# A change to a kernel

A Trainium2 kernel in raw Bass. Each change is traced through the code before it is run; then its result is given, and at the end why.

## The inputs

From the reference program:

~~~python
kernel_name = 'mk_early_fusion_d1_tok_img512_r4_da2184'
~~~

The reference program's inputs, by name, type and shape:

~~~text
x: float32 [16, 3, 224, 224]
txt: float32 [16, 128, 128]
L0_tok_W: float32 [128, 2352]
L0_tok_b: float32 [128]
L0_tok_class_token: float32 [1, 128]
L0_tok_pos_embed: float32 [65, 128]
L0_attn_Wqk: float32 [128, 256]
L0_attn_bqk: float32 [256]
L0_attn_lepe_w: float32 [128, 1, 3]
L0_attn_lepe_b: float32 [128]
L0_ffn_gate_w: float32 [8, 128]
L0_ffn_biases: float32 [8]
L0_ffn_w1: float32 [8, 128, 256]
L0_ffn_w3: float32 [8, 128, 256]
L0_ffn_w2: float32 [8, 256, 128]
L0_ffn_sw1: float32 [128, 256]
L0_ffn_sw3: float32 [128, 256]
L0_ffn_sw2: float32 [256, 128]
~~~

## The kernel

This version passes the check below. Parts that the changes do not touch are left out, as marked.

~~~python
import numpy as np
import concourse.bass as bass
from concourse import mybir
from contextlib import ExitStack
F32 = mybir.dt.float32
F32R = mybir.dt.float32r
BF16 = mybir.dt.bfloat16
I32 = mybir.dt.int32
U32 = mybir.dt.uint32
ALU = mybir.AluOpType
ACT = mybir.ActivationFunctionType
AX = mybir.AxisListType
P = 128
B, CH, IMG, GRID = 16, 3, 224, 8
PATCH = IMG // GRID
IN_D = CH * PATCH * PATCH
KB = IN_D // P
KR = IN_D - KB * P
D = 128
NP_, NT = GRID * GRID, 128
SEQ = 1 + NP_ + NT
NTOK = B * SEQ
H, HD = 8, 16
G = B // 2
LN_EPS, Z_EPS = 1e-5, 1e-6
E, HID = 8, 256
J = 3 * G + 1
CLS = J - 1
NID = J * P
CAP = 3328
TILES = (2 * NTOK - E) // P + E
ROW = D + 1
BIG = 1 << 20
U = 8
SLOTS = 2
# ... lines 36 to 38 left out
C_ID, C_TRI, C_MASK = 0, P, 2 * P
C_COS = 3 * P
C_SIN = C_COS + 2 * HD
C_CHOICE = C_SIN + 2 * HD
C_RANK = C_CHOICE + E
C_BASE = C_RANK + E
C_ONES = C_BASE + E
C_IOTA = C_ONES + E
# ... lines 47 to 50 left out
NCONST = C_BUF + U
# ... lines 52 to 80 left out
def build(nc, patches, txt, w_tok, cls, pos, wqk, bqk, small, gate_b,
          w1, w3, w2, sw1, sw3, sw2, consts, dests, out):
    xs_dram = nc.dram_tensor("xs_dram", [E * CAP + P, ROW], F32).ap()
    y_dram = nc.dram_tensor("y_dram", [2 * NID, D], F32).ap()
    ctx = ExitStack()
    with ctx:
        def sb(name, shape, dt=F32):
            return ctx.enter_context(nc.sbuf_tensor(name, shape, dt))
        def pb(name):
            return ctx.enter_context(nc.psum_tensor(name, [P, 512], F32))
        def sem(name):
            return ctx.enter_context(nc.semaphore(name))
        def sems(name, n):
            return [sem(f"{name}{i}") for i in range(n)]
        cst = sb("cst", [P, NCONST])
        ident, mask = cst[:, C_ID:C_ID + P], cst[:, C_MASK:C_MASK + P]
        dest_sb = sb("dest_sb", [P, 2 * J + 1], I32)
        wt = sb("wt", [P, KB, D])
        wt_rest = sb("wt_rest", [KR + 1, D])
        cols = sb("cols", [P, 4 + E])
        gate_sb = cols[:, 4:4 + E]
        posb = sb("posb", [P, D])
# ... lines 103 to 120 left out
        xp = [xp_both[:, i] for i in range(2)]
        xr = [sb(f"xr{i}", [KR + 16, P]) for i in range(2)]
        hrow = sb("hrow", [P, J, D])
# ... lines 124 to 126 left out
        rs1, rs2 = sb("rs1", [P, J]), sb("rs2", [P, J])
        nm1, nm2 = sb("nm1", [P, J]), sb("nm2", [P, J])
# ... lines 129 to 142 left out
        s_col = sb("s_col", [P, B])
# ... lines 144 to 149 left out
        bank = [pb(f"bank{i}") for i in range(8)]
        GATE_AT, PLACE_AT, TOTAL_AT = 400, 440, 480
        sc = sb("sc", [P, J, E])
        scb = sb("scb", [P, J, E])
        mx8 = sb("mx8", [P, J, 8])
        ix8 = sb("ix8", [P, J, 8], U32)
# ... lines 156 to 161 left out
        swap, keep = sb("swap", [P, J]), sb("keep", [P, J])
        part = sb("part", [P, 2, 2, J])
# ... lines 164 to 177 stand in the diff
        ge, gn = (att[:, 3 + i].rearrange("p t c -> p (t c)")[:, 0:TILES * E].rearrange("p (t e) -> p t e", e=E)
# ... lines 179 to 193 stand in the diff
        w13_l = w13_flat.bitcast(F32R)
# ... lines 195 to 199 left out
        y_rows = xd[:].rearrange("p j k r -> p (j k r)")[:, 0:2 * J * D].rearrange("p (k j d) -> p k j d", k=2, d=D)
        YC = 6
        CHUNKS = [(a, min(a + YC, J)) for a in range(0, J, YC)]
        first_loaded = sems("first_loaded", len(FIRST))
        s_cst, s_wtok, s_cls, s_pos, s_wqk, s_bq, s_cols, s_ids, s_wexp = (
            sem(n) for n in ("s_cst", "s_wtok", "s_cls", "s_pos", "s_wqk", "s_bq", "s_cols", "s_ids", "s_wexp"))
        x_loaded, txt_loaded = sems("x_loaded", 2), sems("txt_loaded", 3)
        ones_set, turns_set, pad_set, ids_ready = sem("ones_set"), sem("turns_set"), sem("pad_set"), sem("ids_ready")
        chain = sem("chain")
# ... lines 209 to 213 left out
        tok_done, hp_done = sem("tok_done"), sem("hp_done")
# ... lines 215 to 227 left out
        lc_done, tap_done, hl_done, s_done = sem("lc_done"), sem("tap_done"), sem("hl_done"), sem("s_done")
        sr_done, h2_done = sem("sr_done"), sem("h2_done")
        bs2, st2_done, lv2_done, rs2_done, nm2_done, x2_done = (
# ... lines 231 to 238 stand in the diff
        wh_done, wl_done, xh_done = sem("wh_done"), sem("wl_done"), sem("xh_done")
        xs_loaded = sems("xs_loaded", U)
        tx_done, xsT_done, up_done, silu_done, hm_done, th_done, hmT_done, dn_done, ys_done = (
            sems(n, SLOTS) for n in ("tx_done", "xsT_done", "up_done", "silu_done", "hm_done", "th_done",
                                     "hmT_done", "dn_done", "ys_done"))
        y_sent = sems("y_sent", U)
        y_loaded = [sems(f"y_loaded{k}_", len(CHUNKS)) for k in range(2)]
        scaled, fin_first, fin_done, out_sent = sem("scaled"), sem("fin_first"), sem("fin_done"), sem("out_sent")
        block = ctx.enter_context(nc.Block())
        def after(eng, s, value):
            if not isinstance(value, int) or value > 0:
                eng.wait_ge(s, value)
        def tiles_of(g):
            return list(range(3 * g, 3 * g + 3)) + ([CLS] if g == G - 1 else [])
        def rows_of(j):
            return B if j == CLS else P
# ... lines 255 to 259 left out
            return ap.rearrange("p (t b) -> p t b", b=2)[:, :, b]
# ... lines 261 to 266 stand in the diff
        def slot(u, back):
# ... lines 268 to 296 left out
        def _(sp):
# ... lines 298 to 300 left out
            for i, (a, b) in enumerate(FIRST):
                sp.dma_start(wt[:, a:b, :], w_of_block[:, a:b, :]).then_inc(first_loaded[i], 16)
                sp.dma_start(xp[0][:, a:b, :], patches_of(0)[:, a:b, :]).then_inc(first_loaded[i], 16)
            sp.dma_start(wt_rest[:], w_tok[KB * P:IN_D + 1, :]).then_inc(s_wtok, 16)
# ... lines 305 to 310 stand in the diff
                sp.dma_start(xp[p], patches_of(g)).then_inc(x_loaded[p], 16)
                sp.dma_start(xr[p][0:KR, :], patches[g * IN_D + KB * P:(g + 1) * IN_D, :]).then_inc(x_loaded[p], 16)
# ... lines 313 to 317 left out
                if g == 2:
                    sp.dma_start(sw13[:, 0:HID], sw1[:, :]).then_inc(s_wexp, 16)
                    sp.dma_start(sw13[:, HID:2 * HID], sw3[:, :]).then_inc(s_wexp, 16)
                    sp.dma_start(sw2_sb[:], sw2.rearrange("(k q) d -> q k d", q=P)).then_inc(s_wexp, 16)
# ... lines 322 to 354 stand in the diff
                                 y_dram[k * NID + a * P:k * NID + a * P + rows * (b - a), :].rearrange(
# ... lines 356 to 362 stand in the diff
            sp.wait_ge(out_sent, 16 * sum(len(out_views(c)) for c in range(len(CHUNKS))))
        @block.scalar
        def _(act):
            A = nc.scalar.activation
# ... lines 367 to 377 left out
            def inverse_log(g):
                act.wait_ge(den_done, g + 1)
                A(zl[:], bank[0 if g == G - 1 else 5][:, 0:2 * SEQ], ACT.Ln, bias=Z_EPS).then_inc(zl_done, 1)
            def inverse(g):
                act.wait_ge(zl_done, g + 1)
                after(act, ot_done, g)
                A(zr[:], zl[:], ACT.Exp, scale=-1.0).then_inc(zr_done, 1)
            def columns2(g):
                act.wait_ge(x2_turned, g + 1)
                nc.scalar.copy(x2T[:, 3 * P * g:3 * P * g + 3 * P], bank[6][:, 0:3 * P]).then_inc(x2T_done, 1)
# ... lines 388 to 391 left out
            def scores(g):
                act.wait_ge(gate_done, g + 1)
                nc.scalar.copy(sc[:, 3 * g:3 * g + 3, :], bank[6][:, GATE_AT:GATE_AT + 3 * E].rearrange(
                    "p (j e) -> p j e", e=E)).then_inc(sc_done, 1)
            def exps_most(g):
                act.wait_ge(qka_done, g + 1)
                after(act, ftb_done, g)
                A(ex[:, 0:2, :], bank[0][:].rearrange("p (t c) -> p t c", t=2), ACT.Exp, bias=-1.0).then_inc(exa_done, 1)
            def exps_rest(g):
                act.wait_ge(qkb_done, g + 1)
                A(ex[:, 2, :], bank[1][:, 0:2 * D], ACT.Exp, bias=-1.0).then_inc(exb_done, 1)
            def centre_tap(g):
                act.wait_ge(xT_done, g + 1)
                after(act, s_done, g - 1)
                A(hl[g % 2][:], xT[g % 2][:], ACT.Identity, bias=cols[:, 3:4], scale=cols[:, 1:2]).then_inc(lc_done, 1)
            def queries(g):
                act.wait_ge(qT_done, g + 1)
                after(act, num_done, g)
                nc.scalar.copy(qq[:, 0, 1:SEQ, :].rearrange("p t b -> p (t b)"), bank[2][:, 0:2 * (SEQ - 1)]).then_inc(qc_done, 1)
            def turned_queries(g):
                act.wait_ge(qrT_done, g + 1)
                after(act, num_done, g)
                nc.scalar.copy(qq[:, 1, 1:SEQ, :].rearrange("p t b -> p (t b)"), bank[3][:, 0:2 * (SEQ - 1)]).then_inc(qrc_done, 1)
# ... lines 415 to 431 left out
            def key_sums(g):
                act.wait_ge(kst_done, g + 1)
                for b in range(2):
                    last = A(ksm[:, b, :], mask, ACT.Copy, scale=kst[:, b:b + 1])
                last.then_inc(ksm_done, 1)
# ... lines 437 to 471 left out
            A(ex_c[:], bank[1][0:B, 0:2 * D], ACT.Exp, bias=-1.0).then_inc(cls_act, 1)
            act.wait_ge(s_cols, 32)
# ... lines 474 to 480 stand in the diff
                        nc.scalar.copy(qq[:, k, 0, :], bank[6][:, 32:34]).then_inc(cls_act, 1)
# ... lines 482 to 492 stand in the diff
                    exps_rest(i)
# ... lines 494 to 500 left out
                if i >= 1:
# ... lines 502 to 510 stand in the diff
                    rstd1(i + 1)
# ... lines 512 to 522 left out
            def shared_silu(c, m):
                n = shared_cols(c)[1]
# ... lines 525 to 537 stand in the diff
                last = A(lv2[0:rows, at], mv2[0:rows, at, 1], ACT.Ln, bias=LN_EPS)
            last.then_inc(lv2_done, 1)
            act.wait_ge(lv2_done, G)
            for rows, at in last_tiles:
                last = A(rs2[0:rows, at], lv2[0:rows, at], ACT.Exp, scale=-0.5)
# ... lines 543 to 569 stand in the diff
            sent_reg = act.alloc_register("sent")
            act.reg_mov(sent_reg, 0)
            def gate(n, u):
                at, q = slot(u, 0), u % 2
                act.wait_ge(up_done[at], turns(n, u, 0))
                after(act, hm_done[slot(u, 2)], turns(n, u, 2))
                A(hs[q][:], bank[2 + q][:, 0:HID], ACT.Silu).then_inc(silu_done[at], 1)
# ... lines 577 to 591 left out
            def act_step(n, u):
# ... lines 593 to 596 left out
                if exists(n, u, 2):
# ... lines 598 to 608 stand in the diff
            shared_silu(EARLY, 1)
            shared_silu(EARLY + 1, 0)
            second_results(0)
# ... lines 612 to 620 stand in the diff
        @block.gpsimd
# ... lines 622 to 628 stand in the diff
                    src = cst[:, at + HD * min(t, 1):at + HD * min(t, 1) + HD]
                    nc.gpsimd.tensor_copy(table[:, t, :].rearrange("p (h d) -> p h d", d=HD),
                                          src.rearrange("p (h d) -> p h d", h=1).broadcast_to([P, 2 * H, HD])
# ... lines 632 to 645 stand in the diff
                    rows = rows_of(j)
# ... lines 647 to 665 left out
        def _(dve):
            V = nc.vector
            steps = [0]
            def then(ins):
                steps[0] += 1
                ins.then_inc(chain, 1)
                dve.wait_ge(chain, steps[0])
# ... lines 673 to 687 left out
            def mean_texts(turn, first, end):
                dve.wait_ge(rsx_done, turn)
                V.scalar_tensor_tensor(out=texts_of(nm1, first, end), in0=texts_of(mv1[:, :, 0], first, end), scalar=-1.0,
# ... lines 691 to 697 stand in the diff
            def mean1(g):
                dve.wait_ge(rs1_done, g + 1)
                less_mean(nm1, mv1, rs1, P, slice(3 * g, 3 * g + 1)).then_inc(nm1_done, 1)
            def mean2(g):
                dve.wait_ge(rs2_done, g + 1)
                less_mean(nm2, mv2, rs2, P, slice(3 * g, 3 * g + 3)).then_inc(nm2_done, 1)
# ... lines 704 to 709 left out
            def elu_rest(g):
                dve.wait_ge(exb_done, g + 1)
                V.scalar_tensor_tensor(out=ft[:, 2, :], in0=ex[:, 2, :], scalar=1.0, in1=bank[1][:, 0:2 * D],
                                       op0=ALU.min, op1=ALU.max).then_inc(ftb_done, 1)
# ... lines 714 to 720 left out
            def turn(g):
                dve.wait_ge(cs_done, g + 1)
                after(dve, kv_done, g)
                after(dve, qrT_done, g)
                V.tensor_tensor(rr[:], cc[:], ss[:], ALU.add).then_inc(rr_done, 1)
# ... lines 726 to 735 left out
            def tap_before(g):
                x, y, n = xT[g % 2], hl[g % 2], 2 * (SEQ - 1)
                dve.wait_ge(lc_done, g + 1)
                V.scalar_tensor_tensor(out=y[:, 2:2 + n], in0=x[:, 0:n], scalar=cols[:, 0:1], in1=y[:, 2:2 + n],
                                       op0=ALU.mult, op1=ALU.add).then_inc(tap_done, 1)
            def tap_behind(g):
                x, y, n = xT[g % 2], hl[g % 2], 2 * (SEQ - 1)
                dve.wait_ge(tap_done, g + 1)
                V.scalar_tensor_tensor(out=y[:, 0:n], in0=x[:, 2:2 + n], scalar=cols[:, 2:3], in1=y[:, 0:n],
                                       op0=ALU.mult, op1=ALU.add).then_inc(hl_done, 1)
            def attended(g):
                dve.wait_ge(zr_done, g + 1)
                dve.wait_ge(num_done, g + 1)
                V.tensor_tensor(ot[:], bank[4][:, 0:2 * SEQ], zr[:], ALU.mult).then_inc(ot_done, 1)
            def mixed(g):
                dve.wait_ge(ot_done, g + 1)
                dve.wait_ge(hl_done, g + 1)
                V.tensor_tensor(s_all[:, g, :], ot[:], hl[g % 2][:], ALU.add).then_inc(s_done, 1)
            def second_rows(g):
                dve.wait_ge(sr_done, g + 1)
                at = slice(3 * g, 3 * g + 3)
                V.tensor_tensor(hrow[:, at, :], bank[3][:, 0:3 * D].rearrange("p (t d) -> p t d", t=3), hrow[:, at, :],
                                ALU.add).then_inc(h2_done, 1)
# ... lines 759 to 764 stand in the diff
                dve.wait_ge(sc_done, g + 1)
                then(V.tensor_tensor(scb[:, a:b, :], sc[:, a:b, :],
# ... lines 767 to 772 stand in the diff
                then(last)
# ... lines 774 to 835 left out
            dve.wait_ge(s_cols, 32)
# ... lines 837 to 843 stand in the diff
                    tap_behind(i - 1)
# ... lines 845 to 882 left out
            def shared_add(c):
# ... lines 884 to 887 left out
                else:
                    V.tensor_tensor(hrow[0:B, CLS, :], bank[3][0:B, 0:D], hrow[0:B, CLS, :], ALU.add).then_inc(sh_add, 1)
            def remainder_w13(e):
# ... lines 891 to 989 stand in the diff
                    dve.wait_ge(sg_done, 1)
# ... lines 991 to 1034 left out
            def first_results(c):
# ... lines 1036 to 1038 left out
                for j in range(a, b):
                    last = V.scalar_tensor_tensor(
                        out=hrow[0:rows, j, :], in0=y_rows[0:rows, 0, j, :], scalar=weight[0:rows, 0, j:j + 1],
                        in1=hrow[0:rows, j, :], op0=ALU.mult, op1=ALU.add)
# ... lines 1043 to 1053 stand in the diff
            shared_mul(EARLY, 0)
# ... lines 1055 to 1057 left out
            shared_add(EARLY)
# ... lines 1059 to 1069 stand in the diff
            first_results(4)
            for c in range(2, len(CHUNKS)):
                all_results(c)
        @block.tensor
        def _(pe):
            M, T = nc.tensor.matmul, nc.tensor.transpose
# ... lines 1076 to 1092 stand in the diff
                after(pe, qc_done, g)
# ... lines 1094 to 1103 left out
            def project_rest(g):
                after(pe, ftb_done, g)
                project_tile(bank[1][:, 0:2 * D], text_cols(xT[g % 2], 2 + P, 1)).then_inc(qkb_done, 1)
            def mixed_rows(g):
                pe.wait_ge(s_done, g + 1)
                pe.wait_ge(qrc_done, g + 1)
# ... lines 1110 to 1119 stand in the diff
                    last = T(text_cols(ps, P, b), src[:, 1 + b, 0:D], ident)
                return last
            def turn_queries(g):
# ... lines 1123 to 1129 left out
                             start=(t == 0), stop=(t == 2))
# ... lines 1131 to 1136 stand in the diff
                pe.wait_ge(xm_done, g + 1)
# ... lines 1138 to 1143 left out
            def attend(g):
# ... lines 1145 to 1153 left out
                for b in range(2):
# ... lines 1155 to 1161 stand in the diff
                    last = T(bank[6][:, P * t:P * t + rows], xd[0:rows, j, 0, 0:D], ident[0:rows, 0:rows])
                last.then_inc(x2_turned, 1)
            def gate(g):
# ... lines 1165 to 1198 left out
            for i in range(2):
                last = T(bank[6][:, 32 * (1 + i):32 * (1 + i) + B], ft_c[:, D * i:D * i + D], ident[0:B, 0:B])
# ... lines 1201 to 1225 stand in the diff
                if i >= 2:
# ... lines 1227 to 1245 left out
            def shared_down(c):
# ... lines 1247 to 1251 left out
                for t in range(max(n // P, 1)):
                    rows = min(n, P)
                    for m in range(2):
# ... lines 1255 to 1287 stand in the diff
                if u >= back:
# ... lines 1289 to 1384 left out
~~~

## The check

Each version is built for the chip and then run in the instruction-level simulator with its race detector on. The run must end, and the outputs must be finite and agree with the reference within bounds. A version can fail by a data race, a semaphore race, a deadlock, NaN or inf, wrong values, a read of memory that it has not written, or a refusal by the build. The simulator fills memory that was never written with NaN and refuses most reads of bytes that still belong to an earlier tile.

## Change 1, to the kernel above

~~~diff
--- before.py
+++ after.py
@@ -164,14 +164,11 @@
         by_slot = sb("by_slot", [P, 2, J])
         t_n = sb("t_n", [P, 2, U])
         tab_n = sb("tab_n", [P, 2, U], I32)
-        eq, wk, pick_u = (sb(n, [P, J, E]) for n in ("eq", "wk", "pick_u"))
-        top = sb("top", [P, 2, J])
-        rk = sb("rk", [P, J])
         mx = sb("mx", [P, J])
         sg = sb("sg", [P, 2, J])
         weight = sb("weight", [P, 2, J])
-        n_e = sb("n_e", [P, E])
-        tn = sb("tn", [P, E])
+        t_w = sb("t_w", [P, E])
+        raw8 = sb("raw8", [P, J, 8])
         ti = sb("ti", [P, 2, E], I32)
         tf = sb("tf", [P, E])
         te = sb("te", [P, E])
@@ -179,15 +176,15 @@
                   for i in range(2))
         t_e = sb("t_e", [P, TILES])
         t_s = sb("t_s", [P, TILES])
-        t_r = sb("t_r", [P, 2, TILES])
+        t_r = sb("t_r", [P, TILES])
         tab_e = sb("tab_e", [P, TILES], I32)
         tab_r = sb("tab_r", [P, TILES], I32)
-        tab_p = sb("tab_p", [P, E], I32)
         xd = sb("xd", [P, J, 2, ROW])
-        pad = sb("pad", [P, ROW])
         sh_s = [sb(f"sh_s{m}", [P, 3 * P]) for m in range(2)]
         sh_h = [sb(f"sh_h{m}", [P, 3 * P]) for m in range(2)]
-        xs = [sb(f"xs{u}", [P, ROW]) for u in range(U)]
+        xs_all = sb("xs_all", [P, U, ROW])
+        xs = [xs_all[:, u] for u in range(U)]
+        pad = xs_all[:, 0:3]
         xsT_h = [sb(f"xsT_h{u}", [P, P], F32R) for u in range(2)]
         xsT_l = [sb(f"xsT_l{u}", [P, P], F32R) for u in range(2)]
         w13_flat = w13[:].rearrange("p e h -> p (e h)")
@@ -231,8 +228,8 @@
             sem(n) for n in ("bs2", "st2_done", "lv2_done", "rs2_done", "nm2_done", "x2_done"))
         x2_turned, x2T_done, gate_done, sc_done = (sem(n) for n in ("x2_turned", "x2T_done", "gate_done", "sc_done"))
         both_done, place_done, pr_done, pos_done = (sem(n) for n in ("both_done", "place_done", "pr_done", "pos_done"))
-        total_ready, twice_done = sem("total_ready"), sem("twice_done")
-        scattered, padded, tab_done, ends_done = sem("scattered"), sem("padded"), sem("tab_done"), sem("ends_done")
+        raw_done, twice_done = sem("raw_done"), sem("twice_done")
+        scattered, padded, tab_done = sem("scattered"), sem("padded"), sem("tab_done")
         top_done, sg_done, weight_done, slots_done = sem("top_done"), sem("sg_done"), sem("weight_done"), sem("slots_done")
         sh_up, sh_act, sh_mul, sh_down, sh_add = (
             sem(n) for n in ("sh_up", "sh_act", "sh_mul", "sh_down", "sh_add"))
@@ -261,6 +258,9 @@
         def up_banks(c, m):
             return [(5, 7), (2, 1), (4, 0)][(2 * c + m + (1 if c >= EARLY else 0)) % 3]
         SH = G + 1
+        def weighed_by_act(c):
+            a, b = CHUNKS[c]
+            return a if a == CLS else (a + b) // 2 if b == CLS else b
         EARLY = 6
         def shared_cols(c):
             return (384 * c, 384) if c < G else (CLS * P, B)
@@ -305,6 +305,15 @@
             sp.wait_ge(ones_set, 2)
             sp.dma_start(xr[0][0:KR, :], patches[KB * P:IN_D, :]).then_inc(s_wtok, 16)
             sp.dma_start(hrow[:, 4:6, :], txt[2:4].rearrange("b t d -> t b d")).then_inc(txt_loaded[1], 16)
+            def blank(k):
+                n = min(3 * P, CAP - 3 * P * k) // P
+                if k == 0:
+                    sp.wait_ge(pad_set, 2)
+                after(sp, padded, 16 * k)
+                rows = xs_dram[0:E * CAP, :].rearrange("(e c) r -> e c r", e=E)[:, 3 * P * k:3 * P * k + n * P, :]
+                sp.dma_start(rows.rearrange("e (p t) r -> p e (t r)", t=n),
+                             pad[:, 0:n, :].rearrange("p (o t) r -> p o (t r)", o=1).broadcast_to([P, E, n * ROW])
+                             ).then_inc(padded, 16)
             for g in range(1, G):
                 p = g % 2
                 after(sp, tok_done, g - 1)
@@ -322,33 +331,36 @@
                     sp.dma_start(w13[:, :, 0:HID], w1.rearrange("e d h -> d e h")).then_inc(s_wexp, 16)
                     sp.dma_start(w13[:, :, HID:2 * HID], w3.rearrange("e d h -> d e h")).then_inc(s_wexp, 16)
                     sp.dma_start(w2_sb[:], w2.rearrange("e (k q) d -> q e k d", q=P)).then_inc(s_wexp, 16)
-            sp.wait_ge(pad_set, 2)
-            sp.dma_start(xs_dram[E * CAP:, :], pad[:]).then_inc(padded, 16)
-            sp.wait_ge(ends_done, 1)
-            for row in [sp.value_load(tab_p[0:1, e:e + 1], min_val=0, max_val=E * CAP - P) for e in range(E // 2)]:
-                sp.dma_start(xs_dram[bass.ds(row, P), :], pad[:]).then_inc(padded, 16)
+                if g >= 3:
+                    blank(g - 3)
+            for k in range(G - 3, G + 1):
+                blank(k)
+            sp.wait_ge(padded, 16 * (G + 1))
+            sp.dma_start(xs_dram[E * CAP:, :], pad[:, 0, :]).then_inc(padded, 16)
             sp.wait_ge(tab_done, 1)
+            rows = [sp.value_load(tab_r[0:1, u:u + 1], min_val=0, max_val=E * CAP) for u in range(U)]
+            sp.wait_ge(padded, 16 * (G + 2))
             sp.wait_ge(scattered, 16 * 2 * J)
-            sp.wait_ge(padded, 16 * (E + 1))
+            for u in range(U):
+                sp.dma_start(xs[u], xs_dram[bass.ds(rows[u], P), :]).then_inc(xs_loaded[u], 16)
+            sp.wait_ge(tab_done, 3)
+            needed = [[sp.value_load(tab_n[0:1, k, u:u + 1], min_val=16, max_val=16 * (TILES // U)) for u in range(U)]
+                      for k in range(2)]
             used = [sp.alloc_register(f"used{k}") for k in range(U // SLOTS)]
-            def load_tiles(n, first=False):
+            def load_tiles(n):
                 for u in range(U):
                     row = sp.value_load(tab_r[0:1, bass.ds(U * n + u, 1)], min_val=0, max_val=E * CAP)
-                    if not first:
-                        sp.wait_ge(hm_done[u % SLOTS], used[u // SLOTS])
-                    sp.dma_start(xs[u][:], xs_dram[bass.ds(row, P), :]).then_inc(xs_loaded[u], 16)
-            load_tiles(0, first=True)
+                    sp.wait_ge(hm_done[u % SLOTS], used[u // SLOTS])
+                    sp.dma_start(xs[u], xs_dram[bass.ds(row, P), :]).then_inc(xs_loaded[u], 16)
             for k in range(U // SLOTS):
                 sp.reg_mov(used[k], k + 1)
             with sp.Fori(1, TILES // U) as n:
                 load_tiles(sp.snap(n))
                 for k in range(U // SLOTS):
                     sp.reg_add(used[k], used[k], U // SLOTS)
-            sp.wait_ge(tab_done, 2)
             for k in range(2):
-                needed = [sp.value_load(tab_n[0:1, k, u:u + 1], min_val=16, max_val=16 * (TILES // U)) for u in range(U)]
                 for u in range(U):
-                    sp.wait_ge(y_sent[u], needed[u])
+                    sp.wait_ge(y_sent[u], needed[k][u])
                 for c, (a, b) in enumerate(CHUNKS):
                     rows = rows_of(a)
                     sp.dma_start(y_rows[0:rows, k, a:b, :],
@@ -356,7 +368,7 @@
                                      "(j q) d -> q j d", q=rows)).then_inc(y_loaded[k][c], 16)
             for c in range(len(CHUNKS)):
                 sp.wait_ge(fin_done, c + 1)
-                for dst, src in out_views(c)[0::2]:
+                for dst, src in out_views(c)[0::(1 if c < 2 else 2)]:
                     sp.dma_start(dst, src).then_inc(out_sent, 16)
             for u in range(U):
                 sp.wait_ge(y_sent[u], 16 * (TILES // U))
@@ -474,7 +486,7 @@
             def round_w13(e):
                 part = slice(e * 2 * HID, (e + 1) * 2 * HID)
                 nc.scalar.copy(w13_h[:, part], w13_flat[:, part]).then_inc(wh_done, 1)
-            for i in range(-1, G):
+            for i in range(-1, G - 1):
                 if i == 0:
                     act.wait_ge(cls_pe, C_QKT)
                     for k in range(2):
@@ -482,11 +494,6 @@
                     nc.scalar.copy(kc[:], bank[6][:, 64:65]).then_inc(cls_act, 1)
                 if i >= 1:
                     inverse(i - 1)
-                if i == G - 1:
-                    act.wait_ge(s_wexp, 96)
-                    act.wait_ge(tok_done, G)
-                    for e in range(E // 2):
-                        round_w13(e)
                 if i >= 0:
                     exps_most(i)
                     by_turns(i)
@@ -502,9 +509,6 @@
                     norm2(i - 1)
                 if i >= 0:
                     queries(i)
-                if i == G - 1:
-                    for e in range(E // 2, E):
-                        round_w13(e)
                 if i >= 1:
                     columns2(i - 1)
                 if i + 1 < G:
@@ -525,13 +529,32 @@
                 act.wait_ge(sh_up, 2 * c + m + 1)
                 after(act, sh_mul, 2 * c - 1 + m)
                 A(sh_s[m][:, 0:n], bank[up_banks(c, m)[0]][:, 0:n], ACT.Silu).then_inc(sh_act, 1)
+            act.wait_ge(s_wexp, 96)
+            act.wait_ge(tok_done, G)
+            inverse(G - 2)
+            exps_most(G - 1)
+            exps_rest(G - 1)
+            round_w13(0)
+            centre_tap(G - 1)
+            by_turns(G - 1)
+            queries(G - 1)
+            round_w13(1)
+            round_w13(2)
+            round_w13(3)
+            key_sums(G - 1)
+            rstd2(G - 2)
+            turned_queries(G - 1)
+            inverse_log(G - 1)
             inverse(G - 1)
             act.preload_act_table(ACT.Silu)
+            norm2(G - 2)
+            shared_silu(0, 0)
             act.wait_ge(s_done, G)
             nc.scalar.copy(s_col[:].rearrange("p (g b) -> p g b", b=2), s_all[:, :, 0:2]).then_inc(s_done, 1)
-            shared_silu(0, 0)
+            columns2(G - 2)
             shared_silu(0, 1)
             act.preload_act_table_set("natural_log_exp_and_others")
+            scores(G - 2)
             act.wait_ge(st2_done, G + 1)
             last_tiles = [(P, slice(3 * (G - 1), CLS)), (B, slice(CLS, J))]
             for rows, at in last_tiles:
@@ -543,27 +566,31 @@
             last.then_inc(rs2_done, 1)
             act.preload_act_table(ACT.Silu)
             shared_silu(1, 0)
+            shared_silu(1, 1)
+            act.wait_ge(nm2_done, G)
+            A(xd[:, CLS - 1, 0, 0:D], hrow[:, CLS - 1, :], ACT.Identity, bias=nm2[:, CLS - 1:CLS],
+              scale=rs2[:, CLS - 1:CLS]).then_inc(x2_done, 1)
+            shared_silu(2, 0)
             act.wait_ge(x2_turned, G)
             nc.scalar.copy(x2T[:, 3 * P * (G - 1):3 * P * (G - 1) + 3 * P + B], bank[6][:, 0:3 * P + B]).then_inc(x2T_done, 1)
+            shared_silu(2, 1)
+            act.wait_ge(gate_done, G)
+            nc.scalar.copy(sc[:, 3 * (G - 1):CLS, :], bank[6][:, GATE_AT:GATE_AT + 3 * E].rearrange("p (j e) -> p j e", e=E))
+            nc.scalar.copy(sc[0:B, CLS, :], bank[6][0:B, GATE_AT + 3 * E:GATE_AT + 4 * E]).then_inc(sc_done, 1)
+            act.wait_ge(x2_done, G + 1)
             for j in tiles_of(G - 1):
                 rows = rows_of(j)
                 nc.scalar.copy(xd[0:rows, j, 1, 0:D], xd[0:rows, j, 0, 0:D]).then_inc(twice_done, 1)
-            shared_silu(1, 1)
-            act.wait_ge(gate_done, G)
-            nc.scalar.copy(sc[:, 3 * (G - 1):CLS, :], bank[6][:, GATE_AT:GATE_AT + 3 * E].rearrange("p (j e) -> p j e", e=E))
-            nc.scalar.copy(sc[0:B, CLS, :], bank[6][0:B, GATE_AT + 3 * E:GATE_AT + 4 * E]).then_inc(sc_done, 1)
-            shared_silu(2, 0)
-            act.wait_ge(ends_done, 1)
-            act.wait_ge(pad_set, 2)
-            ends = [act.value_load(tab_p[0:1, e:e + 1], min_val=0, max_val=E * CAP - P) for e in range(E // 2, E)]
-            for row in ends[0:2]:
-                act.dma_start(xs_dram[bass.ds(row, P), :], pad[:]).then_inc(padded, 16)
-            shared_silu(2, 1)
-            for row in ends[2:4]:
-                act.dma_start(xs_dram[bass.ds(row, P), :], pad[:]).then_inc(padded, 16)
-            for c in range(3, EARLY):
-                shared_silu(c, 0)
-                shared_silu(c, 1)
+            shared_silu(3, 0)
+            round_w13(4)
+            shared_silu(3, 1)
+            round_w13(5)
+            shared_silu(4, 0)
+            round_w13(6)
+            shared_silu(4, 1)
+            shared_silu(5, 0)
+            round_w13(7)
+            shared_silu(5, 1)
             act.wait_ge(top_done, 1)
             A(sg[:], by_slot[:], ACT.Exp, scale=-1.0).then_inc(sg_done, 1)
             act.preload_act_table(ACT.Silu)
@@ -598,11 +625,10 @@
                     result(n, u)
             expert_steps(act, act_step, 2)
             def second_results(c):
-                a, b = CHUNKS[c]
-                rows = rows_of(a)
+                a = CHUNKS[c][0]
                 act.wait_ge(y_loaded[1][c], 16)
-                for j in range(a, b):
-                    last = A(y_rows[0:rows, 1, j, :], y_rows[0:rows, 1, j, :], ACT.Copy, scale=weight[0:rows, 1, j:j + 1])
+                for j in range(a, weighed_by_act(c)):
+                    last = A(y_rows[:, 1, j, :], y_rows[:, 1, j, :], ACT.Copy, scale=weight[:, 1, j:j + 1])
                 last.then_inc(scaled, 1)
             act.wait_ge(weight_done, 1)
             shared_silu(EARLY, 0)
@@ -612,9 +638,9 @@
             shared_silu(EARLY + 1, 1)
             shared_silu(EARLY + 2, 0)
             shared_silu(EARLY + 2, 1)
-            for c in range(1, len(CHUNKS)):
+            for c in range(1, len(CHUNKS) - 1):
                 second_results(c)
-            for c in range(len(CHUNKS)):
+            for c in range(2, len(CHUNKS)):
                 act.wait_ge(fin_done, c + 1)
                 for dst, src in out_views(c)[1::2]:
                     act.dma_start(dst, src).then_inc(out_sent, 16)
@@ -622,7 +648,7 @@
         def _(pool):
             for i in range(2):
                 nc.gpsimd.memset(xr[i][:], 1.0).then_inc(ones_set, 1)
-            nc.gpsimd.memset(pad[:], 0.0).then_inc(pad_set, 1)
+            nc.gpsimd.memset(pad, 0.0).then_inc(pad_set, 1)
             pool.wait_ge(s_cst, 16)
             for table, at in ((cosx, C_COS), (sinx, C_SIN)):
                 for t in range(3):
@@ -632,14 +658,16 @@
                                           ).then_inc(turns_set, 1)
             pool.wait_ge(s_ids, 16)
             pool.wait_ge(pad_set, 1)
-            nc.gpsimd.tensor_copy(pad[:, D:D + 1].bitcast(I32), dest_sb[:, 2 * J:2 * J + 1]).then_inc(pad_set, 1)
+            nc.gpsimd.tensor_copy(pad[:, :, D:D + 1].bitcast(I32), dest_sb[:, 2 * J:2 * J + 1].rearrange(
+                "p (t o) -> p t o", t=1).broadcast_to([P, 3, 1])).then_inc(pad_set, 1)
             nc.gpsimd.tensor_copy(xd[:, :, :, D:D + 1].bitcast(I32),
                                   dest_sb[:, 0:2 * J].rearrange("p (j k o) -> p j k o", k=2, o=1)
                                   ).then_inc(ids_ready, 1)
             pool.wait_ge(ids_ready, 1)
             for g in range(G):
                 pool.wait_ge(pos_done, g + 1)
-                pool.wait_ge(x2_done, g + 1)
+                pool.wait_ge(x2_done, g + 2 if g == G - 1 else g + 1)
+                pool.wait_ge(padded, 16 * (g + 2 if g == G - 1 else g + 1))
                 if g == G - 1:
                     pool.wait_ge(twice_done, len(tiles_of(g)))
                 for j in tiles_of(g):
@@ -691,7 +719,7 @@
                                        in1=texts_of(rs1, first, end), op0=ALU.mult, op1=ALU.mult).then_inc(nmx_done, 1)
             def patch_rows(g):
                 dve.wait_ge(tok_done, g + 1)
-                V.tensor_tensor(hrow[:, 3 * g, :], bank[7][:, 0:D], posb[:], ALU.mult).then_inc(hp_done, 1)
+                V.tensor_tensor(hrow[:, 3 * g, :], bank[3 if g == 1 else 7][:, 0:D], posb[:], ALU.mult).then_inc(hp_done, 1)
             def patch_stats(g):
                 dve.wait_ge(hp_done, g + 1)
                 tile_stats(st1, mv1, [3 * g], bs1, seen1).then_inc(st1_done, 1)
@@ -759,6 +787,9 @@
             def second_stats(g):
                 dve.wait_ge(h2_done, g + 1)
                 tile_stats(st2, mv2, [3 * g, 3 * g + 1, 3 * g + 2], bs2, seen2).then_inc(st2_done, 1)
+            def raw_best(g):
+                for j in tiles_of(g):
+                    V.max(raw8[:, j, :], sc[:, j, :]).then_inc(raw_done, 1)
             def choices(g):
                 tiles = tiles_of(g)
                 a, b, n = 3 * g, (J if g == G - 1 else 3 * g + 3), len(tiles)
@@ -767,6 +798,8 @@
                                      gateb_sb[:].rearrange("p (o e) -> p o e", o=1).broadcast_to([P, n, E]), ALU.add))
                 for j in tiles:
                     last = V.max(mx8[:, j, :], scb[:, j, :])
+                if g < G - 1:
+                    raw_best(g)
                 then(last)
                 for j in tiles:
                     last = V.max_index(ix8[:, j, :], mx8[:, j, :], scb[:, j, :])
@@ -837,7 +870,7 @@
             dve.wait_ge(cls_act, C_SET)
             dve.wait_ge(cls_dve, C_KVC)
             dve.wait_ge(small_set, 4)
-            for i in range(G):
+            for i in range(G - 1):
                 if i >= 1:
                     mean1(i)
                     heads(i - 1)
@@ -891,99 +924,103 @@
                 dve.wait_ge(wh_done, e + 1)
                 part = slice(e * 2 * HID, (e + 1) * 2 * HID)
                 V.tensor_tensor(w13_l[:, part], w13_flat[:, part], w13_h[:, part], ALU.subtract).then_inc(wl_done, 1)
-            for e in range(5):
-                remainder_w13(e)
+            def per_tile(ap):
+                return ap.rearrange("p (j o) -> p j o", o=1).broadcast_to([P, ap.shape[1], E])
+            def every_tile(ap):
+                return ap.rearrange("p (o e) -> p o e", o=1).broadcast_to([P, TILES, E])
+            iota = cst[:, C_IOTA:C_IOTA + TILES]
+            mean1(G - 1)
+            heads(G - 2)
+            tap_behind(G - 2)
+            choices(G - 3)
+            attended(G - 2)
+            mixed(G - 2)
+            elu_most(G - 1)
+            elu_rest(G - 1)
+            turn_parts(G - 1)
+            second_rows(G - 2)
+            turn(G - 1)
+            tap_before(G - 1)
+            second_stats(G - 2)
             heads(G - 1)
+            mean2(G - 2)
+            positions(G - 3)
             tap_behind(G - 1)
-            choices(G - 2)
             attended(G - 1)
             mixed(G - 1)
+            remainder_w13(0)
+            second_rows(G - 1)
+            remainder_w13(1)
+            second_stats(G - 1)
             shared_mul(0, 0)
-            shared_mul(0, 1)
-            second_rows(G - 1)
+            dve.wait_ge(sr_done, G + 1)
             V.tensor_tensor(hrow[0:B, CLS, :], bank[3][0:B, 3 * D:4 * D], hrow[0:B, CLS, :], ALU.add).then_inc(h2_done, 1)
-            second_stats(G - 1)
             dve.wait_ge(h2_done, G + 1)
             tile_stats(st2, mv2, [CLS], bs2, seen2).then_inc(st2_done, 1)
-            positions(G - 2)
+            shared_mul(0, 1)
+            choices(G - 2)
             dve.wait_ge(rs2_done, G)
             dve.wait_ge(st2_done, G + 1)
             for rows, at in ((P, slice(3 * (G - 1), CLS)), (B, slice(CLS, J))):
                 last = less_mean(nm2, mv2, rs2, rows, at)
             last.then_inc(nm2_done, 1)
             dve.wait_ge(nm2_done, G)
-            for j in tiles_of(G - 1):
+            for j in (CLS - 3, CLS - 2, CLS):
                 rows = rows_of(j)
                 last = V.tensor_scalar(xd[0:rows, j, 0, 0:D], hrow[0:rows, j, :], rs2[0:rows, j:j + 1], nm2[0:rows, j:j + 1],
                                        ALU.mult, ALU.add)
             last.then_inc(x2_done, 1)
+            positions(G - 2)
             shared_add(0)
             shared_mul(1, 0)
-            for e in range(5, E):
-                remainder_w13(e)
             shared_mul(1, 1)
-            choices(G - 1)
+            remainder_w13(2)
+            remainder_w13(3)
             shared_mul(2, 0)
-            positions(G - 1)
-            V.tensor_copy(n_e[:], bank[6][:, TOTAL_AT:TOTAL_AT + E]).then_inc(total_ready, 1)
-            dve.wait_ge(total_ready, 1)
-            then(V.tensor_tensor(tn[:], n_e[:], cst[:, C_BASE:C_BASE + E], ALU.add))
-            then(V.tensor_copy(tab_p[:], tn[:]))
-            V.tensor_scalar(tn[:], n_e[:], float(P - 1), None, ALU.add).then_inc(ends_done, 1)
             shared_add(1)
             shared_mul(2, 1)
+            choices(G - 1)
             shared_mul(3, 0)
-            def per_tile(ap):
-                return ap.rearrange("p (j o) -> p j o", o=1).broadcast_to([P, ap.shape[1], E])
-            def every_tile(ap):
-                return ap.rearrange("p (o e) -> p o e", o=1).broadcast_to([P, TILES, E])
-            iota = cst[:, C_IOTA:C_IOTA + TILES]
-            dve.wait_ge(ends_done, 1)
-            then(V.tensor_copy(ti[:, 0, :], tn[:]))
+            positions(G - 1)
+            shared_add(2)
+            then(V.tensor_scalar(ti[:, 0, :], bank[6][:, TOTAL_AT:TOTAL_AT + E], float(P - 1), None, ALU.add))
             then(V.tensor_scalar(ti[:, 1, :], ti[:, 0, :], 7, None, ALU.arith_shift_right))
             then(V.tensor_copy(tf[:], ti[:, 1, :]))
+            V.tensor_scalar(t_w[:], tf[:], float(-P), float(CAP), ALU.mult, ALU.add)
             then(V.tensor_tensor_scan(te[:], cst[:, C_ONES:C_ONES + E], tf[:], 0.0, ALU.mult, ALU.add))
             then(V.tensor_tensor(ge[:], per_tile(iota), every_tile(te[:]), ALU.is_ge))
-            then(V.tensor_reduce(t_e[:], ge[:], AX.X, ALU.add))
-            shared_add(2)
             shared_mul(3, 1)
-            then(V.tensor_tensor(gn[:], ge[:], every_tile(tf[:]), ALU.mult))
+            then(V.tensor_tensor(gn[:], ge[:], every_tile(t_w[:]), ALU.mult))
             then(V.tensor_reduce(t_s[:], gn[:], AX.X, ALU.add))
-            then(V.tensor_tensor(t_s[:], iota, t_s[:], ALU.subtract))
-            then(V.tensor_scalar(t_r[:, 0, :], t_e[:], float(CAP), None, ALU.mult))
-            then(V.scalar_tensor_tensor(out=t_r[:, 1, :], in0=t_s[:], scalar=float(P), in1=t_r[:, 0, :],
-                                        op0=ALU.mult, op1=ALU.add))
-            then(V.tensor_scalar(t_r[:, 1, :], t_r[:, 1, :], float(E * CAP), None, ALU.min))
-            then(V.tensor_copy(tab_r[:], t_r[:, 1, :]))
-            then(V.tensor_scalar(t_e[:], t_e[:], float(E - 1), float(2 * D), ALU.min, ALU.mult))
-            V.tensor_copy(tab_e[:], t_e[:]).then_inc(tab_done, 1)
+            then(V.scalar_tensor_tensor(out=t_r[:], in0=iota, scalar=float(P), in1=t_s[:], op0=ALU.mult, op1=ALU.add))
+            V.tensor_scalar(tab_r[:], t_r[:], float(E * CAP), None, ALU.min).then_inc(tab_done, 1)
             shared_mul(4, 0)
             shared_add(3)
             shared_mul(4, 1)
-            shared_mul(5, 0)
+            then(V.tensor_reduce(t_e[:], ge[:], AX.X, ALU.add))
+            dve.wait_ge(tab_done, 1)
+            V.tensor_scalar(tab_e[:], t_e[:], float(E - 1), float(2 * D), ALU.min, ALU.mult).then_inc(tab_done, 1)
+            shared_add(4)
             for k in range(2):
                 last = V.tensor_scalar(t_n[:, k, :], cst[:, C_BUF:C_BUF + U], te[:, E - 2 + k:E - 1 + k], None, ALU.add)
             then(last)
             then(V.tensor_copy(tab_n[:], t_n[:]))
             then(V.tensor_scalar(tab_n[:], tab_n[:], 3, None, ALU.arith_shift_right))
             V.tensor_scalar(tab_n[:], tab_n[:], 4, None, ALU.logical_shift_left).then_inc(tab_done, 1)
-            shared_add(4)
+            shared_mul(5, 0)
+            remainder_w13(4)
             shared_mul(5, 1)
-            then(V.tensor_reduce(top[:, 0, :], sc[:], AX.X, ALU.max))
-            then(V.tensor_tensor(eq[:], sc[:], per_tile(top[:, 0, :]), ALU.is_equal))
-            then(V.tensor_tensor(wk[:], eq[:], cst[:, C_RANK:C_RANK + E].rearrange("p (o e) -> p o e", o=1)
-                                 .broadcast_to([P, J, E]), ALU.mult))
-            then(V.tensor_reduce(rk[:], wk[:], AX.X, ALU.max))
-            then(V.tensor_tensor(pick_u[:], wk[:], per_tile(rk[:]), ALU.is_equal))
-            then(V.scalar_tensor_tensor(out=eq[:], in0=pick_u[:], scalar=-1e30, in1=sc[:], op0=ALU.mult, op1=ALU.add))
+            raw_best(G - 1)
             V.tensor_tensor(swap[:], ix8[:, :, 0], ix8[:, :, 1], ALU.is_gt)
-            then(V.tensor_reduce(top[:, 1, :], eq[:], AX.X, ALU.max))
+            dve.wait_ge(raw_done, J)
             then(V.tensor_scalar(keep[:], swap[:], -1.0, 1.0, ALU.mult, ALU.add))
-            for k in range(2):
-                V.tensor_tensor(part[:, k, 0, :], top[:, k, :], keep[:], ALU.mult)
-                last = V.tensor_tensor(part[:, k, 1, :], top[:, 1 - k, :], swap[:], ALU.mult)
-            then(last)
-            V.tensor_tensor(by_slot[:], part[:, :, 0, :], part[:, :, 1, :], ALU.add).then_inc(top_done, 1)
+            best = raw8[:, :, 0:2].rearrange("p j k -> p k j")
+            V.tensor_tensor(part[:, 0], best, keep[:].rearrange("p (k j) -> p k j", k=1).broadcast_to([P, 2, J]), ALU.mult)
+            then(V.tensor_tensor(part[:, 1], best[:, ::-1, :], swap[:].rearrange("p (k j) -> p k j", k=1)
+                                 .broadcast_to([P, 2, J]), ALU.mult))
+            V.tensor_tensor(by_slot[:], part[:, 0], part[:, 1], ALU.add).then_inc(top_done, 1)
+            for e in range(5, E):
+                remainder_w13(e)
             shared_add(5)
             def weights(step):
                 if step == 2:
@@ -1043,11 +1080,18 @@
                 last.then_inc(fin_first, 1)
             def all_results(c):
                 a, b = CHUNKS[c]
+                m = weighed_by_act(c)
                 rows = rows_of(a)
                 dve.wait_ge(fin_first, c + 1)
-                dve.wait_ge(scaled, c + 1)
-                V.tensor_tensor(hrow[0:rows, a:b, :], hrow[0:rows, a:b, :], y_rows[0:rows, 1, a:b, :], ALU.add
-                                ).then_inc(fin_done, 1)
+                dve.wait_ge(y_loaded[1][c], 16)
+                for j in range(m, b):
+                    last = V.scalar_tensor_tensor(
+                        out=hrow[0:rows, j, :], in0=y_rows[0:rows, 1, j, :], scalar=weight[0:rows, 1, j:j + 1],
+                        in1=hrow[0:rows, j, :], op0=ALU.mult, op1=ALU.add)
+                if m > a:
+                    dve.wait_ge(scaled, c + 1)
+                    last = V.tensor_tensor(hrow[:, a:m, :], hrow[:, a:m, :], y_rows[:, 1, a:m, :], ALU.add)
+                last.then_inc(fin_done, 1)
             dve.wait_ge(weight_done, 1)
             dve.wait_ge(sh_add, EARLY)
             first_results(0)
@@ -1059,11 +1103,11 @@
             first_results(2)
             all_results(0)
             shared_mul(EARLY + 1, 1)
+            dve.wait_ge(sh_add, EARLY + 1)
+            first_results(3)
             shared_mul(EARLY + 2, 0)
             shared_add(EARLY + 1)
             shared_mul(EARLY + 2, 1)
-            dve.wait_ge(sh_add, EARLY + 2)
-            first_results(3)
             all_results(1)
             shared_add(EARLY + 2)
             dve.wait_ge(sh_add, EARLY + 3)
@@ -1076,17 +1120,18 @@
             def tokens(g, part):
                 p = g % 2
                 first, end = ((0, 5), (5, 10), (10, 15), (15, KB + 1))[part]
+                ps = bank[3 if g == 1 else 7]
                 if first == 0:
-                    after(pe, hp_done, g)
+                    after(pe, hp_done, 0 if g == 1 else g)
                     after(pe, x_loaded[p], 32 * (g // 2 + p))
                 for k in range(first, min(end, KB)):
                     if g == 0 and k in FIRST_AT:
                         pe.wait_ge(first_loaded[FIRST_AT[k]], 32)
-                    M(bank[7][:, 0:D], xp[p][:, k, :], wt[:, k, :], start=(k == 0), stop=False)
+                    M(ps[:, 0:D], xp[p][:, k, :], wt[:, k, :], start=(k == 0), stop=False)
                 if end > KB:
                     if g == 0:
                         pe.wait_ge(s_wtok, 32)
-                    M(bank[7][:, 0:D], xr[p][0:KR + 1, :], wt_rest[:], start=False, stop=True).then_inc(tok_done, 1)
+                    M(ps[:, 0:D], xr[p][0:KR + 1, :], wt_rest[:], start=False, stop=True).then_inc(tok_done, 1)
             def turn_rows(g):
                 pe.wait_ge(xrow_done, g + 1)
                 pe.wait_ge(xtext_done, g + 1)
@@ -1110,10 +1155,11 @@
                 T(bank[3][:, 0:P], s_all[:, g, 2:2 + P], ident)
                 for b in range(2):
                     last = T(bank[3][:, P * (1 + b):P * (2 + b)], text_cols(s_all[:, g, :], 2 + P, b), ident)
-                if g == G - 1:
-                    pe.wait_ge(s_done, G + 1)
-                    last = T(bank[3][0:B, 3 * P:4 * P], s_col[:], ident)
                 last.then_inc(sr_done, 1)
+            def mixed_cls():
+                pe.wait_ge(s_done, G + 1)
+                pe.wait_ge(h2_done, G)
+                T(bank[3][0:B, 3 * P:4 * P], s_col[:], ident).then_inc(sr_done, 1)
             def feature_rows(ps, src):
                 T(ps[:, 0:P], src[:, 0, 0:D], ident)
                 for b in range(2):
@@ -1131,6 +1177,8 @@
                 last.then_inc(ks_done, 1)
             def turn_turned(g):
                 after(pe, h2_done, g)
+                if g == 0:
+                    pe.wait_ge(hp_done, 2)
                 feature_rows(bank[3], rr).then_inc(qrT_done, 1)
             def sums(g):
                 pe.wait_ge(rr_done, g + 1)
@@ -1155,7 +1203,7 @@
                     last = M(of_batch(bank[4][:, 0:2 * SEQ], b), kvm[:, b, :], qq[:, 1, :, b], start=True, stop=True)
                 last.then_inc(num_done, 1)
             def turn_second(g):
-                pe.wait_ge(x2_done, g + 1)
+                pe.wait_ge(x2_done, g + 2 if g == G - 1 else g + 1)
                 after(pe, pr_done, g)
                 for t, j in enumerate(tiles_of(g)):
                     rows = rows_of(j)
@@ -1201,25 +1249,29 @@
             last.then_inc(cls_pe, 1)
             M(bank[5][:, 0:D], ft_c[0:1, D:2 * D], xcls[0:1, :], start=True, stop=True).then_inc(cls_pe, 1)
             pe.wait_ge(small_set, 4)
-            for i in range(G):
-                if i >= 1:
+            tokens(1, 0)
+            turn_rows(0)
+            tokens(1, 1)
+            project_most(0)
+            project_rest(0)
+            tokens(1, 2)
+            tokens(1, 3)
+            for i in range(1, G - 1):
+                if i > 1:
                     tokens(i, 3)
-                    turn_queries(i - 1)
+                turn_queries(i - 1)
                 if i >= 2:
                     turn_second(i - 2)
-                if i >= 1:
-                    sums(i - 1)
-                    turn_turned(i - 1)
+                sums(i - 1)
+                turn_turned(i - 1)
                 if i >= 2:
                     gate(i - 2)
                 turn_rows(i)
-                if i >= 1:
-                    attend(i - 1)
+                attend(i - 1)
                 project_most(i)
                 if i + 1 < G:
                     tokens(i + 1, 0)
-                if i >= 1:
-                    mixed_rows(i - 1)
+                mixed_rows(i - 1)
                 project_rest(i)
                 if i + 1 < G:
                     tokens(i + 1, 1)
@@ -1255,33 +1307,51 @@
                         last = M(bank[3][0:rows, D * t:D * t + D], sh_h[m][:, P * t:P * t + rows], sw2_sb[:, m, :],
                                  start=(m == 0), stop=(m == 1))
                 last.then_inc(sh_down, 1)
+            tokens(G - 1, 3)
+            turn_queries(G - 2)
+            turn_second(G - 3)
+            sums(G - 2)
+            turn_turned(G - 2)
+            gate(G - 3)
+            turn_rows(G - 1)
+            attend(G - 2)
+            project_most(G - 1)
+            project_rest(G - 1)
             pe.wait_ge(s_wexp, 96)
+            turn_queries(G - 1)
+            mixed_rows(G - 2)
+            place(G - 3)
             shared_up(0, 0)
-            turn_queries(G - 1)
-            shared_up(0, 1)
-            turn_second(G - 2)
             sums(G - 1)
             turn_turned(G - 1)
-            gate(G - 2)
             attend(G - 1)
-            place(G - 2)
+            shared_up(0, 1)
             mixed_rows(G - 1)
             shared_up(1, 0)
+            turn_second(G - 2)
+            mixed_cls()
+            gate(G - 2)
+            shared_up(1, 1)
             shared_down(0)
-            shared_up(1, 1)
             shared_up(2, 0)
+            place(G - 2)
+            shared_up(2, 1)
+            shared_down(1)
             turn_second(G - 1)
             gate(G - 1)
-            shared_up(2, 1)
-            shared_down(1)
+            shared_up(3, 0)
+            shared_down(2)
             place(G - 1)
-            for c in range(3, EARLY):
-                shared_up(c, 0)
-                shared_down(c - 1)
-                shared_up(c, 1)
+            shared_up(3, 1)
+            shared_up(4, 0)
+            shared_up(4, 1)
+            shared_down(3)
+            shared_up(5, 0)
+            shared_down(4)
+            shared_up(5, 1)
             shared_down(EARLY - 1)
             pe.wait_ge(sh_add, EARLY)
-            pe.wait_ge(tab_done, 1)
+            pe.wait_ge(tab_done, 2)
             at_w2 = {}
             carried = {u: pe.alloc_register(f"at_w2_{u}") for u in range(U - 4, U)}
             def expert_at(u, back):
~~~

### Trace

1. Hunks in order.
- Buffers: `eq`, `wk`, `pick_u`, `top`, `rk`, `n_e`, `tn`, `tab_p` go. `t_w`, `raw8` come, and `t_r` loses a plane. `xs` and `pad` become views of `xs_all`.
- Semaphores: `total_ready` and `ends_done` go, `raw_done` comes.
- New helper `weighed_by_act`.
- SP: `blank(k)` fills `xs_dram` during loading; first tile loads, `needed` and output DMAs change.
- ACT: last trip unrolled, one normalisation moved to it, rounding respaced, dynamic padding removed, last result chunk dropped.
- Pool: three-row `pad`, new waits on `padded` and `x2_done`.
- DVE: `patch_rows(1)` from bank 3; `raw_best`; last trip unrolled; tile tables rewritten; raw top two from `raw8`; `all_results` shares weighting.
- PE: `tokens(1)` in bank 3, `mixed_cls`, new order, `tab_done` 2.

2. Does blanking cover `xs_dram`? `CAP` is 3328, 3P is 384. `blank` 0 to 7 write 384 rows per expert, `blank(8)` has `min(384, 3328 - 3072) // P` = 2, so 256 rows. Loop trips g = 3..7 issue k = 0..4, and `range(G - 3, G + 1)` issues 5..8. Each waits `16 * k`, so they are serial. After 144 the tail DMA takes `padded` to 160 = `16 * (G + 2)`.

3. Can a scatter land before its blank? After group g an expert holds at most 384(g+1) rows, since a token takes an expert once. Pool waits `16 * (g + 1)`, covering blanks 0..g. For g = 7 it waits 144, which covers the 16 CLS rows as well.

4. `pad` shares bytes with `xs[0..2]`. Loads into `xs[u]` follow `sp.wait_ge(padded, 16 * (G + 2))`, when every DMA reading `pad` has completed. `pad_set` 2 precedes the first blank, and the id copy writes [P,3,1] from a [P,1,1] broadcast. Where `s_ids` is loaded is left out.

5. `x2_done`: ACT gives one each for groups 0..6, then DVE one and ACT one for group 7, total 9. Could DVE's increment stand in for `norm2(6)`? DVE waits `rs2_done` G, which ACT raises after issuing `norm2(G - 2)` on its FIFO queue. Waits for the last group use g+2 = 9. DVE writes tiles 21, 22, 24 and ACT tile 23, matching `tiles_of(7)`.

6. Bank 3 for `tokens(1)`: DVE reads it in `patch_rows(1)`, raising `hp_done` to 2. The next visible write of the bank is `turn_turned(0)`, behind `pe.wait_ge(hp_done, 2)`. `mixed_cls` waits `h2_done` G, after `second_rows(G - 1)` has read its columns, and raises `sr_done` to 9, which DVE awaits.

7. Tile tables. `t_w` = CAP − 128·tiles. Summed over passed experts it gives e·CAP − 128·start, and adding 128·iota gives the wanted row. `t_w` has no increment, but two `then` instructions issued after it complete before `gn` reads it on a FIFO engine. `tab_done` goes 1 (`tab_r`), 2 (`tab_e`), 3 (`tab_n`); SP waits 1 and 3, PE waits 2. These agree with the visible readers.

8. `raw_best` and its count. Seven groups of three give 21, the last gives four more: 25 = J. In `choices`, `then(last)` attaches to the earlier `V.max` on `mx8`, still before its wait, so `max_index` is ordered. The two largest of `raw8` equal the old top two, ties included.

9. Is each operand of the new weight block ordered? The lines in issue order are `raw_best(G - 1)`, `V.tensor_tensor(swap[:], ix8[:, :, 0], ix8[:, :, 1], ALU.is_gt)`, `dve.wait_ge(raw_done, J)`, then `then(V.tensor_scalar(keep[:], swap[:], -1.0, 1.0, ALU.mult, ALU.add))`. `keep` reads all of `swap`, [P, 25].
What orders that read behind the write? `swap` has no `then_inc`. `raw_done` is raised only inside `raw_best`, and all 25 of those instructions are issued before `swap`. So the wait at 25 can pass while `swap` is still in the pipeline. No `chain` wait stands between the two.

10. What did the old block have? There `then(V.tensor_reduce(top[:, 1, :], ...))` came after `swap` and before `keep`; its wait on `chain` showed that a later instruction of the FIFO queue had finished, and hence `swap` too. The change removes that reduction and puts a wait on earlier work in its place.

11. Could the engine's own order excuse this? The Trainium skill's VectorE page says the pipeline drain does not make a same-engine read-after-write safe: without a semaphore or an intervening op, the next op was measured reading stale tails. The wait is handled by the sequencer alone and is not an intervening engine op. So the read of `swap` by `keep` is unordered on every schedule. Later `part[:, 1]` reads `swap` after `keep`'s `then`, which is safe, but `keep` itself is not.

12. The remaining places. `best[:, ::-1, :]` is a negative step on a free dimension of [P,2,J], with inputs ordered by `raw_done`. `part[:, 0]` is followed by a `then` on `part[:, 1]`, so `by_slot` is ordered. Chunks: c = 3 is (18, 24) with m = 21; c = 4 gives m = a, so ACT does nothing and `scaled` needs only reach 4, which ACT's c = 0..3 supply. Output DMAs: SP sends every view for c < 2 and ACT starts at c = 2, so the total holds.

13. ACT/PE order in the unrolled tail: `columns2(G - 2)` needs `turn_second(G - 2)`, which PE issues after `shared_up(1, 0)`. The banks of that call, (4, 0), are last used by attention, and no visible wait makes a cycle with ACT's `shared_silu(0, 1)`. Some helper bodies are left out.

14. Weighing: padding, counts and tile arithmetic close. The one finding is the unsynchronised `swap` to `keep` read on DVE, present on every schedule, which the race detector should report as two unordered accesses to the same SBUF bytes. Stale values would give wrong weights, but the race is met first. The forecast is a data race.

Verdict before the run: it fails with a data race (chance of passing: 6 in 100).

### Result

The version failed with a data race.

~~~text
RaceCondition: Single-core race (core 0)
READ(swap) without proper synchronization with prior op WRITE(swap) which is DVE instruction #432, but this READ is only synchronized with DVE instructions through #431.
Prior Instruction I-2341 : DVE TensorTensor out=[dt.float32@swap_set:[[25, 128], [1, 25]]] in=[dt.uint32@ix8_set:[[200, 128], [8, 25]], dt.uint32@ix8_set+1:[[200, 128], [8, 25]]] op=AluOpType.is_gt 
Current Instruction I-2343 : DVE TensorScalarPtr wait:S[raw_done]>=25 out=[dt.float32@keep_set:[[25, 128], [1, 25]]] in=[dt.float32@swap_set:[[25, 128], [1, 25]], -1, 1] op0=AluOpType.mult reverse0=False op1=AluOpType.add reverse1=False apply_transpose=False is_tensor_scalar_addr=False is_scalar_tensor_tensor=False is_tensor_tensor_scan=False negate_second_output=False  update:S[chain]++1
  Fil
~~~

## Trying a fix

Steps 9 to 11 of the trace found this fault. WRITE(swap) is DVE #432; the READ by `keep`, I-2343, waits only for `raw_done` >= 25, which proves DVE work through #431. A repair must put `swap` in front of the last instruction that this wait counts.

~~~diff
--- before.py
+++ after.py
@@ -1011,6 +1011,6 @@
             remainder_w13(4)
             shared_mul(5, 1)
+            V.tensor_tensor(swap[:], ix8[:, :, 0], ix8[:, :, 1], ALU.is_gt)
             raw_best(G - 1)
-            V.tensor_tensor(swap[:], ix8[:, :, 0], ix8[:, :, 1], ALU.is_gt)
             dve.wait_ge(raw_done, J)
             then(V.tensor_scalar(keep[:], swap[:], -1.0, 1.0, ALU.mult, ALU.add))
~~~

The four `V.max` of `raw_best(G - 1)` now follow `swap` in the FIFO queue, so `raw_done` at 25 proves that `swap` finished before `keep` reads it. No count or buffer changes. `ix8` was written in `choices`, well before. The risk is a second fault hidden behind this race, in the expert loop or in `all_results`, whose chunk and semaphore counts close on the printed lines; left-out bodies keep some doubt. Chance of passing: 82 in 100.

The patched version failed with a data race.

~~~text
RaceCondition: Single-core race (core 0)
READ(hrow) without proper synchronization with prior op WRITE(hrow) which is DVE instruction #699, but this READ is only synchronized with DVE instructions through #694.
Prior Instruction I-2603 : DVE TensorScalarPtr out=[dt.float32@hrow_set+2816:[[3200, 128], [1, 128]]] in=[dt.float32@xd_set+2816:[[6450, 128], [1, 128]], dt.float32@weight_set+22:[[50, 128], [1, 1]], dt.float32@hrow_set+2816:[[3200, 128], [1, 128]]] op0=AluOpType.mult reverse0=False op1=AluOpType.add reverse1=False apply_transpose=False is_tensor_scalar_addr=False is_scalar_tensor_tensor=True is_tensor_tensor_scan=False negate_second_output=False 
[cut]
~~~

### A second try, on top of the first

The run shows the first fault gone: `swap` is no longer named, and a race that it hid now shows. `hrow_set+2816` is 22 * 128, tile 22; its inputs are `y_rows` k = 0 and `weight_set+22`. So WRITE(hrow), #699, is the fifth instruction of `first_results(3)`, which covers tiles 18 to 23. The reader is cut off. Change 1 moved `first_results(3)` ahead of `shared_add(EARLY + 1)`, whose group 7 is 384 * 7, tiles 21 to 23. That add likely reads and writes `hrow` there; its body is left out. Only #694 and earlier are proved to it, just before the six writes #695 to #700. A repair has to prove `fin_first` at 4, one count per `first_results`, before that add. A wait there keeps the new order; `first_results(4)` already waits for `sh_add` 9.

~~~diff
--- before.py
+++ after.py
@@ -1107,4 +1107,5 @@
             first_results(3)
             shared_mul(EARLY + 2, 0)
+            dve.wait_ge(fin_first, 4)
             shared_add(EARLY + 1)
             shared_mul(EARLY + 2, 1)
~~~

The fourth `fin_first` increment sits on the last instruction of `first_results(3)`, issued before this wait on the same FIFO engine, so tiles 21 to 23 are written before the add reads them and no cycle arises. The sum is the same in either order, up to rounding. The later `all_results(3)` runs behind `sh_add` 9. The remaining risk is that the cut reader is another instruction, or that `first_results(1)` stands elsewhere in the left-out lines. Chance of passing: 88 in 100.

The patched version passed the check.

The last run confirms both orders: `swap` before `keep`, which the first patched run had already tested alone, and `first_results(3)` before `shared_add(EARLY + 1)`. It does not show the left-out bodies; the patched version was not run on a chip. The two patches together cure both faults. The first try's "A repair must put `swap` in front" is too strong: wrapping the write in `then(...)` also orders it. So is the second try's "A repair has to prove `fin_first` at 4": putting `first_results(3)` back behind `dve.wait_ge(sh_add, EARLY + 2)` would also order the pair.

## Why change 1 failed

The rule for both faults is the VectorE page of the Trainium skill: the drain does not make a same-engine read-after-write safe. A wait is no intervening engine op, so a chip can read stale `swap` and give wrong weights (not run). For `hrow`, `shared_mul(EARLY + 2, 0)` stands between `first_results(3)` and the add. That page reports that one intervening VectorE op removed the stale reads that it measured, so stale values on a chip are less certain there. The race detector asks for a semaphore order all the same.

Before the change, the `chain` wait of `then(V.tensor_reduce(top[:, 1, :], ...))` protected `swap`. For `hrow`, `first_results(3)` stood behind `dve.wait_ge(sh_add, EARLY + 2)`, hence after the add to tiles 21 to 23 had finished. Reversing two accumulations on the same tiles needs proof of order in the new direction, here the wait on `fin_first`.

The trace in hindsight. Step 9 decided the first fault, with step 10 naming the removed `tensor_reduce` that had protected the pair. The trace named no second fault, yet the first repair uncovered one: `first_results(3)` writes `hrow` tiles 18 to 23 and `shared_add(EARLY + 1)` adds to tiles 21 to 23 afterwards, an order the trace never tested. That this add is the reader is likely, since part of `shared_add` is left out; the pass with a wait directly before it bears this out. Step 13 rested on left-out helper bodies, step 4 on the unseen load behind `s_ids`; the patched version, which leaves those lines as they are, passed.

To carry over. When an edit deletes an instruction whose completion wait stood between a write and a read on the same VectorE queue, or swaps two updates of the same tiles, check that the waits left behind, directly or through another engine, or an explicit drain, prove the completion of the write itself or of a compute instruction issued after it on that queue, not only of earlier work.
